# A change to a kernel

A Trainium2 kernel in Tile for eight cores. Each change is traced through the code before it is run; then its result is given, and at the end why.

## The inputs

From the reference program:

~~~python
kernel_name = 'mk_sandwich_d1_jaxref_r8_59b23c'
~~~

The reference program's inputs, by name, type and shape, before any split over the cores:

~~~text
L0_attn_x: bfloat16 [2, 1024, 128]
L0_attn_Wq: bfloat16 [128, 128]
L0_attn_Wk: bfloat16 [128, 128]
L0_attn_Wv: bfloat16 [128, 128]
L0_attn_Wg: bfloat16 [128, 128]
L0_attn_Wgk1: bfloat16 [128, 16]
L0_attn_Wgk2: bfloat16 [16, 128]
L0_attn_bgk2: bfloat16 [128]
L0_attn_gamma: bfloat16 [128]
L0_attn_beta: bfloat16 [128]
L0_attn_Wout: bfloat16 [128, 128]
L0_ffn_Wqkv: bfloat16 [6, 128, 3072]
L0_ffn_q_scale: bfloat16 [6, 64]
L0_ffn_k_scale: bfloat16 [6, 64]
L0_ffn_Wo: bfloat16 [6, 1024, 128]
L0_ffn_ln_g: bfloat16 [6, 128]
L0_ffn_ln_b: bfloat16 [6, 128]
L0_ffn_W1: bfloat16 [6, 128, 682]
L0_ffn_b1: bfloat16 [6, 682]
L0_ffn_W2: bfloat16 [6, 341, 128]
L0_ffn_b2: bfloat16 [6, 128]
~~~

## The kernel

This version passes the check below. Parts that the changes do not touch are left out, as marked.

~~~python
import numpy as np
import ml_dtypes
import concourse.tile as tile
from concourse import bass, mybir
A = mybir.AluOpType
AF = mybir.ActivationFunctionType
AX = mybir.AxisListType
BF = mybir.dt.bfloat16
F32 = mybir.dt.float32
NPB = ml_dtypes.bfloat16
DEPTH = 6
ENGINES = {"kb01.0": "ACT", "kb01.1": "ACT", "kb11.0": "ACT", "kb11.1": "ACT", "osb1.0": "ACT", "osb1.1": "ACT", "p1k01.0": "DVE", "p1k01.1": "DVE", "p1k11.0":
    "POOL", "p1k11.1": "POOL", "p1q1.0": "DVE", "p1q1.1": "DVE", "p1qs01.0": "DVE", "p1qs01.1": "POOL", "p1qs11.0": "DVE", "p1qs11.1": "DVE", "p2k1.0":
    "DVE", "p2k1.1": "DVE", "p2q1.0": "DVE", "p2q1.1": "POOL", "qb01.0": "ACT", "qb01.1": "ACT", "qb11.0": "DVE", "qb11.1": "DVE", "rb01.0": "DVE",
    "rb01.1": "DVE", "rb11.0": "ACT", "rb11.1": "ACT", "sqk1.0": "POOL", "sqk1.1": "DVE", "sqq1.0": "DVE", "sqq1.1": "POOL", "tab000.0": "POOL",
    "tab001.0": "POOL", "tab010.0": "DVE", "tab011.0": "DVE", "tab020.0": "POOL", "tab021.0": "POOL", "tab030.0": "DVE", "tab031.0": "POOL", "tab100.0":
    "DVE", "tab101.0": "POOL", "tab110.0": "DVE", "tab111.0": "POOL", "tab120.0": "DVE", "tab121.0": "POOL", "tab130.0": "POOL", "tab131.0": "POOL",
    "tab200.0": "DVE", "tab201.0": "POOL", "tab210.0": "POOL", "tab211.0": "POOL", "tab220.0": "POOL", "tab221.0": "DVE", "tab230.0": "DVE", "tab231.0":
    "POOL", "tab300.0": "POOL", "tab301.0": "POOL", "tab310.0": "POOL", "tab311.0": "POOL", "tab320.0": "DVE", "tab321.0": "POOL", "tab330.0": "POOL",
    "tab331.0": "DVE", "tab400.0": "POOL", "tab401.0": "DVE", "tab410.0": "DVE", "tab411.0": "DVE", "tab420.0": "POOL", "tab421.0": "POOL", "tab430.0":
    "POOL", "tab431.0": "POOL", "tab500.0": "DVE", "tab501.0": "DVE", "tab510.0": "DVE", "tab511.0": "POOL", "tab520.0": "DVE", "tab521.0": "DVE",
    "tab530.0": "POOL", "tab531.0": "DVE", "v4s1.0": "ACT", "v4s1.1": "DVE", "vb01.0": "ACT", "vb01.1": "ACT", "xf01.0": "POOL", "xf01.1": "POOL",
    "xf11.0": "POOL", "xf11.1": "DVE", "xs01.0": "POOL", "xs01.1": "POOL", "xs11.0": "POOL", "xs11.1": "POOL"}
ORDER = [int(z) for z in """
# ... lines 25 to 54 left out
NEG = -1.0e30
RS = 2.0 ** 20
def input_shard_spec():
    return {"L0_attn_x": (None, ("core_a", "core_b", "hbm"), None)}
def _tables():
    half = np.arange(0, 64, 2, dtype=np.float64)
    inv_freq = 1.0 / 10000.0 ** (half / 64)
    base = (half + 0.4 * 64) / (1.4 * 64)
    t = np.arange(-32, 128, dtype=np.float64)
    fr = inv_freq[:, None] * t[None, :]
    cos, sin = np.cos(fr), np.sin(fr)
    pw = base[:, None] ** ((t[None, :] - 48.0) / 16.0)
    rs = np.sqrt(RS)
    rep = lambda z: np.tile(z, (4, 1))
# ... lines 69 to 87 left out
def kernel(tc, ins, outs):
# ... lines 89 to 91 left out
    I = {k[3:]: v for k, v in ins.items()}
# ... lines 93 to 99 left out
    for e in range(2):
        selw[:, e, :] = -1.0 * ((p[:, None] // 32) == (e + 2 * (p[None, :] // 64)))
    delta = np.broadcast_to((p[:, None, None] % 32 == np.arange(32)[None, :, None]), (128, 32, 16))
    sels = np.zeros((128, 2, 32))
    selT = np.zeros((128, 2, 128))
# ... lines 105 to 111 left out
    for u in range(2):
        for e in range(2):
# ... lines 114 to 116 left out
            for c in range(4):
                hrep[32 * c + 2 * u + e, u, e, 64 * (c % 2):64 * (c % 2) + 64] = 1
    causal = (p[:, None] <= p[None, :]) * 1.0
    bdm = (p[:, None] // 8 == p[None, :] // 8) * 1.0
    cat = [("ident", ident), ("causal", causal), ("bdm", bdm), ("cm", cm), ("mean", np.full((128, 128), 1 / 128.0)), ("sels", sels),
           ("selT", selT), ("hsum", hsum), ("hrep", hrep), ("cq", cq), ("sq", sq_), ("ck", ck), ("sk", sk), ("selw", selw), ("delta", delta)]
# ... lines 123 to 128 left out
    NB = o
    cbig = nc.inline_tensor(bfc(np.concatenate([a.reshape(128, -1) for _, a in cat], 1)), name="cbig")
    lo = (p <= 63)[:, None] * np.ones((1, 128))
    f32c = np.concatenate([ident, (causal - lo) / 16.0, lo / 16.0, np.ones((128, 128)) / 16.0, (1 - lo) / 16.0], 1)
    cf32 = nc.inline_tensor(np.ascontiguousarray(f32c).astype(np.float32), name="cf32")
# ... lines 134 to 144 left out
    with es:
        cp = es.enter_context(tc.sbuf_pool(name="cst", bufs=1))
        wp2 = es.enter_context(tc.sbuf_pool(name="wts", bufs=1))
        ap_ = es.enter_context(tc.sbuf_pool(name="act", bufs=1))
        pp1 = es.enter_context(tc.psum_pool(name="ps1", bufs=2))
        pp2 = es.enter_context(tc.psum_pool(name="ps2", bufs=3))
        def bank(shape=None, dt=F32):
            return pp1.tile(shape or [128, 512], dt, name="bank", tag="bank")
        def bank2():
            return pp2.tile([128, 2, 512], F32, name="bank2", tag="bank2")
        nc.scalar.preload_act_table_set("natural_log_exp_and_others")
        cb = cp.tile([128, NB], BF, name="cb")
        cf = cp.tile([128, 640], F32, name="cf")
        cmk = cp.tile([128, 128], BF, name="cmk")
        fl = cp.tile([128, 64], F32, name="fl")
        x_tok = cp.tile([128, 2, 128], BF, name="x_tok")
        wst = cp.tile([128, 4, 128], BF, name="wst")
        wq1 = cp.tile([128, 128], BF, name="wq1")
        wout = cp.tile([128, 128], BF, name="wout")
        wgk1 = cp.tile([128, 16], BF, name="wgk1")
        wgk2 = cp.tile([16, 128], BF, name="wgk2")
        bgk = cp.tile([1, 128], BF, name="bgk")
        gb = cp.tile([128, 2, 128], BF, name="gb")
        nc.sync.dma_start(out=x_tok[:], in_=I["attn_x"][:, :, :].rearrange("a p f -> p a f"))
        nc.scalar.dma_start(out=wst[:, 0], in_=I["attn_Wk"][:, :])
        nc.scalar.dma_start(out=wst[:, 1], in_=I["attn_Wv"][:, :])
        nc.scalar.dma_start(out=wst[:, 3], in_=I["attn_Wg"][:, :])
        nc.scalar.dma_start(out=wq1[:], in_=I["attn_Wq"][:, :])
        nc.sync.dma_start(out=cb[:, 0:384], in_=cbig[:, 0:384])
        nc.sync.dma_start(out=wgk1[:], in_=I["attn_Wgk1"][:, :])
        nc.sync.dma_start(out=wgk2[:], in_=I["attn_Wgk2"][:, :])
        nc.sync.dma_start(out=bgk[:], in_=I["attn_bgk2"][:].rearrange("(a f) -> a f", a=1))
        nc.sync.dma_start(out=cf[:], in_=cf32[:, :])
        nc.sync.dma_start(out=fl[:], in_=cflag[bass.ds(pid, 1), :, :].rearrange("a p f -> (a p) f"))
        nc.sync.dma_start(out=gb[:, 0], in_=I["attn_gamma"][:].rearrange("(a f) -> a f", a=1).to_broadcast([128, 128]))
        nc.sync.dma_start(out=gb[:, 1], in_=I["attn_beta"][:].rearrange("(a f) -> a f", a=1).to_broadcast([128, 128]))
        nc.sync.dma_start(out=wout[:], in_=I["attn_Wout"][:, :])
        nc.sync.dma_start(out=cb[:, 384:NB], in_=cbig[:, 384:NB])
        def C(n):
            a, w = offs[n]
            return cb[:, a:a + w]
        idb = C("ident")
        idf = cf[:, 0:128]
        eps = cp.tile([128, 1], F32, name="eps")
        nc.vector.memset(eps[:], 1e-5)
        ones1 = cp.tile([1, 256], BF, name="ones1")
        nc.vector.memset(ones1[:], 1.0)
        vec = cp.tile([6, 3, 128], BF, name="vec")
        nc.sync.dma_start(out=vec[:, 0], in_=I["ffn_ln_g"][:, :])
        nc.sync.dma_start(out=vec[:, 1], in_=I["ffn_ln_b"][:, :])
        nc.sync.dma_start(out=vec[:, 2], in_=I["ffn_b2"][:, :])
        qsv = cp.tile([6, 4, 4, 32], BF, name="qsv")
        for n, nm in enumerate(("ffn_q_scale", "ffn_k_scale")):
            for xy in range(2):
                nc.sync.dma_start(out=qsv[:, 2 * n + xy, 0], in_=I[nm][:, 32 * xy:32 * xy + 32])
        b1r = cp.tile([1, 6, 683], BF, name="b1r")
        nc.gpsimd.memset(b1r[:, :, 682:683], 0.0)
        nc.sync.dma_start(out=b1r[:, :, 0:682], in_=I["ffn_b1"][:, :].rearrange("(a l) f -> a l f", a=1))
        vcol = cp.tile([128, 7, 6], F32, name="vcol")
        lnb_bf = cp.tile([128, 6], BF, name="lnb_bf")
        nc.sync.dma_start(out=cmk[:], in_=cmask[bass.ds(pid, 1), :, :].rearrange("a p f -> (a p) f"))
        every = ap_.tile([128, 8, 32], F32, name="every")
        hal = [[ap_.tile([128, 8, 34], BF, name=f"hal{l}_{a}") for a in range(2)] for l in range(6)]
        mid = [[ap_.tile([128, 8, 2], BF, name=f"mid{l}_{a}") for a in range(2)] for l in range(6)]
        fin = [ap_.tile([128, 8, 128], BF, name=f"fin{a}") for a in range(2)]
        flall = ap_.tile([128, 8, 2], F32, name="flall")
        outs_ = [every[:], flall[:]] + [t[:] for z in hal + mid + [fin] for t in z]
        coll = es.enter_context(tc.collective(replica_groups=[list(range(8))], shared_outs=outs_, sems=55))
        semi = [0]
        def bcast(dst, src):
            s = coll.sems[semi[0]]
            semi[0] += 1
            coll.remote_dma_broadcast_einops(dst, src, remote_sem=s, repeat="R p f -> S p R f")
            coll.wait_inc(s, 16, acquire=[dst])
        prev = (pid + 7) % 8
        WQ = [wp2.tile([128, 3072], BF, name=f"wqkv{i}") for i in range(3)]
        WO = [wp2.tile([128, 8, 128], BF, name=f"wo{i}") for i in range(3)]
        def weights(l):
            nc.sync.dma_start(out=WQ[l % 3][:], in_=I["ffn_Wqkv"][l])
            nc.sync.dma_start(out=WO[l % 3][:], in_=I["ffn_Wo"][l].rearrange("(c p) f -> p c f", p=128))
        def load(l):
            w1 = cp.tile([128, 683], BF, name=f"w1_{l}")
            w2 = cp.tile([128, 3, 128], BF, name=f"w2_{l}")
            nc.gpsimd.memset(w1[:, 682:683], 0.0)
            nc.sync.dma_start(out=w1[:, 0:682], in_=I["ffn_W1"][l])
            nc.sync.dma_start(out=w2[0:114, 0:2], in_=I["ffn_W2"][l, 0:228].rearrange("(c p) f -> p c f", p=114))
            nc.sync.dma_start(out=w2[0:113, 2], in_=I["ffn_W2"][l, 228:341])
            Ws[l].update(w1=w1, w2=w2, wqkv=WQ[l % 3], wo=WO[l % 3])
        Ws = [{} for _ in range(DEPTH)]
        for l in range(DEPTH):
            load(l)
            if l < 3:
                weights(l)
        sfl = cp.tile([1, 1], mybir.dt.int32, name="sfl")
        memo = {}
        def ct(sh, dt, name):
            if name not in memo:
                memo[name] = cp.tile(sh, dt, name=name)
            return memo[name]
        def at(sh, dt, name):
            if name not in memo:
                memo[name] = ap_.tile(sh, dt, name=name)
            return memo[name]
        def build(SAFE):
            ops = []
            ENG = {} if SAFE else ENGINES
            LAT = {"PE": 0.25, "DVE": 0.13, "ACT": 0.13, "POOL": 0.13, "SP": 2.2}
            def op(eng, dur, R, W, fn, lat=None, tab=None, alloc=(), nm="", alt=None):
                c = ENG.get(nm)
                if c and alt and c in alt:
                    eng, dur = c, alt[c]
                ops.append(dict(eng=eng, dur=dur, R=R, W=W, fn=fn, tab=tab, alloc=alloc, nm=nm, alt=alt,
                                lat=lat if lat is not None else LAT[eng]))
            VE = {"ACT": lambda o_, i_: nc.scalar.copy(o_, i_), "DVE": lambda o_, i_: nc.vector.tensor_copy(o_, i_), "POOL": lambda o_, i_: nc.gpsimd.tensor_copy(o_, i_)}
            EN = {"DVE": nc.vector, "POOL": nc.gpsimd}
            def ld(name, lat):
                op("SP", .02, [], ["*" + name], lambda: None, lat=lat, nm="ld_" + name + ".0")
            for name, lat in (("x", 0.1), ("cb0", 0.1), ("wgk", 0.3), ("cf", 1.0), ("w", 0.3), ("fl", 2.0), ("gb", 3.0), ("vec", 5.0), ("cb1", 5.0)) + tuple((f"ffw{l}", 9.0 + 5.0 * l) for l in range(DEPTH)):
                ld(name, lat)
            GP = {}
            def G(eng, dur, R, Wr, fn, nm, al=(), **kw):
                op(eng, dur, R.split(), Wr.split(), fn, alloc=[(p_, k) for p_, k in al], nm=nm, **kw)
            def t_wgk1():
                GP["wt"] = bank([128, 512], BF)
                nc.tensor.transpose(GP["wt"][0:16, 0:128], wgk1[:], idb)
# ... lines 270 to 272 left out
            def t_wgk2():
                GP["wt2"] = bank()
                nc.tensor.matmul(GP["wt2"][:, 0:128], wgk1T[:], wgk2[:])
# ... lines 276 to 278 left out
            def t_wpad():
                nc.gpsimd.memset(wpad[:], 0.0)
                nc.gpsimd.tensor_copy(wpad[:, 0, :, 0:8], wq1[:].rearrange("p (h d) -> p h d", h=16))
                nc.gpsimd.tensor_copy(wpad[:, 1, :, 0:8], wst[:, 0].rearrange("p (h d) -> p h d", h=16))
            G("POOL", 1.4, "*w", "wpad", t_wpad, "wpad.0")
            def t_qsv():
                for r in range(1, 4):
                    nc.vector.tensor_copy(qsv[:, :, r], qsv[:, :, 0])
            G("DVE", .3, "*vec", "qsv", t_qsv, "qsv.0")
            def t_vps():
                GP["v"] = bank()
                for n in range(3):
                    nc.tensor.matmul(GP["v"][:, 6 * n:6 * n + 6], vec[:, n], idb[0:6, 0:6])
                for n in range(4):
                    nc.tensor.matmul(GP["v"][:, 18 + 6 * n:24 + 6 * n], qsv[:, n].rearrange("p a b -> p (a b)"), idb[0:6, 0:6])
            G("PE", .4, "qsv *cb0", "P.v", t_vps, "vps.0", al=[("b1", "P.v")])
            def t_vcol():
                nc.vector.tensor_copy(vcol[:].rearrange("p a b -> p (a b)"), GP["v"][:, 0:42])
                nc.vector.tensor_copy(lnb_bf[:], vcol[:, 1, :])
# ... lines 298 to 301 left out
            def LN(a, n, R, src):
                def st():
                    nc.vector.bn_stats(lnst[a][n][:], src())
                    nc.vector.bn_aggr(lnmv[a][n][:], lnst[a][n][:])
                def rs():
                    nc.scalar.activation(lnr[a][n][:], lnmv[a][n][:, 1:2], AF.Ln, bias=eps[:])
                    nc.scalar.activation(lnr[a][n][:], lnr[a][n][:], AF.Exp, scale=-0.5)
                G("DVE", .3, R, f"mv{n}.{a}", st, f"lns{n}.{a}")
                G("ACT", .45, f"mv{n}.{a}", f"lr{n}.{a}", rs, f"lnr{n}.{a}", tab="e")
                return f" mv{n}.{a} lr{n}.{a} "
# ... lines 312 to 333 left out
            def gla_in(a):
                s_ = S2[a]
                K = lambda z: " " + " ".join(w if w[0] == "*" or w[-1] == "!" else f"{w}.{a}" for w in z.split())
                P = {}
# ... lines 338 to 340 left out
                def tr():
                    P["tp"] = bank([128, 512], BF)
                    nc.tensor.transpose(P["tp"][:, 0:128], xn[:, a], idb)
                G("PE", .1, K("xn *cb0"), pn("tp"), tr, f"tp.{a}", al=[("b1", pn("tp"))])
                G("ACT", .16, pn("tp"), K("xnT"), lambda: nc.scalar.copy(xnT[:, 128 * a:128 * a + 128], P["tp"][:, 0:128]), f"xnT.{a}")
                def pr():
                    P["bk"] = bank()
                    nc.tensor.matmul(P["bk"][:], xnT[:, 128 * a:128 * a + 128], wst[:].rearrange("p a b -> p (a b)"), start=True, stop=True)
                    nc.tensor.matmul(P["bk"][:, 256:384], ones1[:, 0:128], bgk[:], start=False, stop=True, skip_group_check=True)
                G("PE", .7, K("xnT *w") + " wst2", pn("bk"), pr, f"pbk.{a}", al=[("b1", pn("bk"))])
                def fab():
                    nc.scalar.activation(s_["ab"][:], P["bk"][:, 256:512], AF.Abs)
                    nc.scalar.activation(s_["ab"][:], s_["ab"][:], AF.Exp, scale=-1.0)
                    nc.scalar.activation(s_["ab"][:], s_["ab"][:], AF.Ln, bias=1.0)
                G("ACT", 1.2, pn("bk"), K("ab"), fab, f"ab.{a}", tab="e")
                G("DVE", .34, pn("bk") + K(" ab"), K("gl"), lambda: nc.vector.scalar_tensor_tensor(s_["gl"][:], P["bk"][:, 256:512], 0.0, s_["ab"][:], op0=A.min, op1=A.subtract), f"gl.{a}")
                def pg():
                    P["gm"] = bank()
                    for n in range(4):
                        nc.tensor.matmul(P["gm"][:, 128 * n:128 * n + 128], cf[:, 128 + 128 * n:256 + 128 * n], s_["gl"][:, 0:128])
                G("PE", 1.8, K("gl *cf"), pn("gm"), pg, f"gm.{a}", al=[("b1", pn("gm"))])
                G("DVE", .2, pn("bk"), K("kt"), lambda: nc.vector.tensor_copy(kt[:, a], P["bk"][:, 0:128]), f"kt.{a}", alt=None)
                G("DVE", .6, pn("gm"), K("gcl"), lambda: nc.vector.tensor_scalar(s_["gcl"][:], P["gm"][:], -80.0, 80.0, op0=A.max, op1=A.min), f"gcl.{a}")
                G("ACT", .2, K("gcl"), K("eneg"), lambda: nc.scalar.activation(s_["eneg"][:], s_["gcl"][:, 0:128], AF.Exp, scale=-1.0), f"eneg.{a}", tab="e")
                G("ACT", .41, K("gcl"), K("colf"), lambda: nc.scalar.activation(colf[:, a].rearrange("p a b -> p (a b)"), s_["gcl"][:, 128:512], AF.Exp), f"colf.{a}", tab="e")
                G("DVE", .2, pn("bk") + K(" eneg"), K("vw"), lambda: nc.vector.tensor_tensor(vw[:, a], P["bk"][:, 128:256], s_["eneg"][:], op=A.mult), f"vw.{a}")
                def psb():
                    P["sb"] = bank()
                    nc.tensor.matmul(P["sb"][:, 0:128], kt[:, a], vw[:, a])
# ... lines 370 to 376 left out
                def gsf():
                    for n in range(2):
                        nc.gpsimd.tensor_tensor(s_["gs"][:, n], silu[:, a], gb[:, n], op=A.mult)
# ... lines 380 to 382 left out
            G("DVE", .6, "sd0.0 sd1.0 sd0.1 sd1.1", "mine", lambda: nc.vector.tensor_reduce(mine[:].rearrange("p (n v) -> p n v", n=4), sd[:].rearrange("p a n (h v) -> p (a n) v h", h=16), axis=AX.X, op=A.add), "mine.0")
            G("POOL", .1, "mine", "every", lambda: bcast(every[:], mine[:]), "every.0", lat=1.3)
            for n in range(2):
                def pqk(n=n):
                    GP[f"qk{n}"] = bank2()
                    for g in range(4):
                        nc.tensor.matmul(GP[f"qk{n}"][:, g // 2, 256 * (g % 2):256 * (g % 2) + 256], wpad[:, n, 4 * g:4 * g + 4, :].rearrange("p a b -> p (a b)"), xnT[:])
                G("PE", .9, "wpad xnT.0 xnT.1", f"P.qk{n}", pqk, f"pqk{n}.0", al=[("b2", f"P.qk{n}")])
                G("ACT", .9, f"P.qk{n}", f"qkp{n}", lambda n=n: nc.scalar.copy(vb0_[:, n], GP[f"qk{n}"][:].rearrange("p a b -> p (a b)")), f"qkp{n}.0")
            def pqT():
                GP["qT"] = bank()
                nc.tensor.matmul(GP["qT"][:, 0:256], wq1[:], xnT[:])
            G("PE", .25, "*w xnT.0 xnT.1", "P.qT", pqT, "pqT.0", al=[("b1", "P.qT")])
            G("ACT", .26, "P.qT", "qT", lambda: nc.scalar.copy(qT[:], GP["qT"][:, 0:256]), "qT.0")
            def gla_mid(a):
                s_ = S2[a]
                am = s_["am"]
                P = {}
                pn = lambda n: f"P.{n}.{a}"
                for i2 in range(2):
                    def pam(i2=i2):
                        P[f"am{i2}"] = bank2()
                        for g in range(4):
                            for i in range(2):
                                ii = 2 * i2 + i
                                nc.tensor.matmul(P[f"am{i2}"][:, i, 128 * g:128 * g + 128], qkp[32 * ii:32 * ii + 32, 1, g, 128 * a:128 * a + 128], qkp[32 * ii:32 * ii + 32, 0, g, 128 * a:128 * a + 128], tile_position=(32 * ii, 0))
                    G("PE", .6, "qkp0 qkp1", pn(f"am{i2}"), pam, f"pam{i2}.{a}", al=[("b2", pn(f"am{i2}"))])
                    G("DVE", 1.14, pn(f"am{i2}") + " *cb0", f"am{i2}.{a}", lambda i2=i2: nc.vector.tensor_tensor(am[:, 2 * i2:2 * i2 + 2].rearrange("p i g t -> p (i g) t"), P[f"am{i2}"][:].rearrange("p i (g t) -> p (i g) t", g=4),
                        C("causal")[:, None, :].to_broadcast([128, 8, 128]), op=A.mult), f"am{i2}.{a}")
                def pob():
                    P["ob"] = bank()
                    for i in range(4):
                        for g in range(4):
                            h = 4 * g + i
                            nc.tensor.matmul(P["ob"][:, 8 * h:8 * h + 8], am[:, i, g], vw[:, a, 8 * h:8 * h + 8], start=True, stop=True)
# ... lines 418 to 421 left out
            def carry():
                evv = every[:].rearrange("p r (a n v) -> p n a v r", a=2, n=2)
                fb = lambda o_: fl[:, o_:o_ + 8][:, None, :].to_broadcast([128, 8, 8])
                for a in range(2):
                    nc.vector.tensor_tensor(dm[:, 0, a], evv[:, 1, a], fb(8), op=A.mult)
                    nc.vector.tensor_tensor(dm[:, 0, a], dm[:, 0, a], fb(16), op=A.add)
                    nc.vector.tensor_tensor(dm[:, 1, a], evv[:, 0, a], fb(24), op=A.mult)
                nc.vector.tensor_tensor_scan(sca[:].rearrange("p a v r -> p (a v r)"), dm[:, 0].rearrange("p a v r -> p (a v r)"),
                                             dm[:, 1].rearrange("p a v r -> p (a v r)"), 0.0, op0=A.mult, op1=A.add)
            G("DVE", 1.2, "every *fl", "sca", carry, "carry.0")
            def gla_out(a):
                s_ = S2[a]
                P = {}
                pn = lambda n: f"P.{n}.{a}"
                K = lambda z: " " + " ".join(w if w[0] == "*" else f"{w}.{a}" for w in z.split())
                def fsc():
                    nc.vector.tensor_tensor(s_["sin"][:].rearrange("p (h v) -> p h v", h=16), sca[:, a, :, 7][:, None, :].to_broadcast([128, 16, 8]), bdmb.rearrange("p (h v) -> p h v", h=16), op=A.mult)
                    nc.vector.tensor_tensor(s_["sc"][:], s_["sin"][:], colf[:, a, 0], op=A.mult)
                G("DVE", .4, "sca " + K("colf"), K("sc"), fsc, f"sc.{a}")
                def po():
                    P["o"] = bank()
                    nc.tensor.matmul(P["o"][:, 0:128], qT[:, 128 * a:128 * a + 128], s_["sc"][:])
                G("PE", .12, "qT " + K("sc"), pn("go"), po, f"pgo.{a}", al=[("b1", pn("go"))])
                def fog():
                    nc.vector.tensor_tensor(s_["og"][:], P["o"][:, 0:128], oin[:, a], op=A.add)
                    nc.vector.tensor_tensor(s_["og"][:], s_["og"][:], epos[:, a], op=A.mult)
                G("DVE", .4, pn("go") + K("oin epos"), K("og"), fog, f"og.{a}")
                d = LN(a, 1, K("og"), lambda: s_["og"][:])
                def fon():
                    nc.vector.scalar_tensor_tensor(s_["og"][:], s_["og"][:], lnmv[a][1][:, 0:1], s_["gs"][:, 0], op0=A.subtract, op1=A.mult)
                    nc.vector.scalar_tensor_tensor(s_["onb"][:], s_["og"][:], lnr[a][1][:], s_["gs"][:, 1], op0=A.mult, op1=A.add)
                G("DVE", .5, d + K("og gs"), K("onb"), fon, f"onb.{a}")
                def ptr():
                    P["t"] = bank([128, 512], BF)
                    nc.tensor.transpose(P["t"][:, 0:128], s_["onb"][:], idb)
                G("PE", .12, K("onb"), pn("gt"), ptr, f"pgt.{a}", al=[("b1", pn("gt"))])
                G("DVE", .13, pn("gt"), K("oT1"), lambda: nc.vector.tensor_copy(s_["oT1"][:], P["t"][:, 0:128]), f"oT1.{a}")
                def py():
                    P["y"] = bank()
                    nc.tensor.matmul(P["y"][:, 0:128], s_["oT1"][:], wout[:])
# ... lines 462 to 467 left out
                def ptx():
                    P["x"] = bank()
                    nc.tensor.transpose(P["x"][:, 0:128], s_["yn"][:], idf)
# ... lines 471 to 478 left out
            def prep(l):
                W = Ws[l]
                W["tq"] = ct([128, 2, 2, 128], BF, name=f"tq{l}")
                W["tk"] = ct([128, 2, 2, 160], BF, name=f"tk{l}")
                P = {}
                def pp_():
                    bk = P["b"] = bank()
                    nc.tensor.matmul(bk[0:1, 0:341], ones1[:, 0:1], b1r[:, l, 0:341], start=True, stop=False)
                    nc.tensor.matmul(bk[0:1, 0:341], lnb_bf[:, l:l + 1], W["w1"][:, 0:341], start=False, stop=True)
                    for c in range(3):
                        nc.tensor.matmul(bk[0:114, 400 + c:401 + c], b1r[:, l, 341 + 114 * c:455 + 114 * c], ones1[:, 0:1], start=True, stop=False)
                        nc.tensor.matmul(bk[0:114, 400 + c:401 + c], W["w1"][:, 341 + 114 * c:455 + 114 * c], lnb_bf[:, l:l + 1], start=False, stop=True)
                def pa_():
                    nc.vector.tensor_copy(b1e[:, l, 0:341], P["b"][0:1, 0:341])
                    nc.vector.tensor_copy(b1g[0:114, l], P["b"][0:114, 400:403])
# ... lines 494 to 498 left out
                        def tabf(nm_=nm_, tb_=tb_, v0=v0, n=n, xy=xy, sg=sg):
                            EN[ENG.get(f"tab{l}{n}{xy}.0", "POOL")].tensor_scalar(W[tb_][:, n % 2, xy], C(nm_), vcol[:, v0 + xy, l:l + 1], sg, op0=A.mult, op1=A.mult)
# ... lines 501 to 510 left out
            NOSYNC = mybir.DependencyInfo(mybir.DependencyClass.NoSync, mybir.DependencyReason.DATA)
            TT = [None, None]
            def tiles(a):
                T = f"_{a}"
# ... lines 515 to 531 left out
            def stream(l, a, W):
                t = TT[a]
                P = {}
# ... lines 535 to 539 left out
                wok = f"*wo{l % 3}"
                def O(eng, dur, R, Wr, fn, al=(), pr="", pw="", **kw):
                    al = [(pool, pk(n)) for pool, n in al]
                    base = (Wr.split() + ["P" + z for z in pw.split()])[0]
                    cnt[base] = cnt.get(base, 0) + 1
                    nm = f"{base}{cnt[base]}.{a}"
                    op(eng, dur, k_(R) + [pk(n) for n in pr.split()], k_(Wr) + [pk(n) for n in pw.split()], fn, alloc=al, nm=nm, **kw)
# ... lines 547 to 550 left out
                def halo():
                    hv = hal[l][a][:, bass.ds(prev, 1), :].rearrange("p a f -> p (a f)")
                    nc.vector.tensor_scalar(xs[:, 0:32], hv[:, 0:32], fl[:, 0:1], None, op0=A.mult)
                    nc.vector.tensor_scalar(xs[64:128, 32:33], hv[64:128, 32:33], fl[64:128, 0:1], None, op0=A.mult)
                O("DVE", .27, "hal", "xsh", halo)
                def proj(o_, n, c, r):
                    for i in range(4):
                        w0 = 1024 * n + 64 * (4 * (c // 2) + i) + 32 * (c % 2)
                        nc.tensor.matmul(o_[32 * i:32 * i + 32], W["wqkv"][:, w0:w0 + 32], r, tile_position=(0, 32 * i))
                XS = "xs0 xs1 xsh "
                kflat = fl3(kb[:])
                for hh in range(2):
                    def pk_(hh=hh):
                        bk = P[f"k{hh}"] = bank2()
                        for c in range(4):
                            proj(bk[:, c // 2, 160 * (c % 2):160 * (c % 2) + 160], 1, 4 * hh + c, xs[:, 0:160])
                    O("PE", .6, XS + wk, "", pk_, al=[("b2", f"k{hh}")], pw=f"k{hh}")
                    O("ACT", .58, "", f"kb{hh}", lambda hh=hh: VE[ech(f"kb{hh}1", "ACT")](kflat[:, 640 * hh:640 * hh + 640].rearrange("p (a b) -> p a b", a=2), P[f"k{hh}"][:, :, 0:320]),
                      pr=f"k{hh}", alt={"ACT": .58, "DVE": .79})
                qflat = fl3(qb[:])
                for hh in range(2):
                    def pq_(hh=hh):
                        bk = P[f"q{hh}"] = bank()
                        for c in range(4):
                            proj(bk[:, 128 * c:128 * c + 128], 0, 4 * hh + c, xs[:, 32:160])
                    O("PE", .48, XS + wk, "", pq_, al=[("b1", f"q{hh}")], pw=f"q{hh}")
                    O("ACT", .48, "", f"qb{hh}", lambda hh=hh: VE[ech(f"qb{hh}1", "ACT")](qflat[:, 512 * hh:512 * hh + 512], P[f"q{hh}"][:]),
                      pr=f"q{hh}", alt={"ACT": .48, "DVE": .65})
                sqk, sqq = t["sqk"], t["sqq"]
                O("DVE", .73, "kb0 kb1", "sqk", alt={"DVE": .73, "POOL": 2.7}, fn=lambda: EN[ech("sqk1", "DVE")].tensor_tensor(sqk[:], kb[:], kb[:], op=A.mult))
                O("DVE", .6, "qb0 qb1", "sqq", alt={"DVE": .6, "POOL": 2.15}, fn=lambda: EN[ech("sqq1", "DVE")].tensor_tensor(sqq[:], qb[:], qb[:], op=A.mult))
                def ssk():
                    P["ss"] = bank()
                    for xy in range(2):
                        for g in range(4):
                            nc.tensor.matmul(P["ss"][32 * g:32 * g + 32, 0:160], sels_[:, 1], sqk[:, g, xy], start=(xy == 0), stop=True,
                                             skip_group_check=xy > 0, tile_position=(0, 32 * g))
                def ssq():
                    for xy in range(2):
                        for g in range(4):
                            nc.tensor.matmul(P["ss"][32 * g:32 * g + 32, 32:160], sels_[:, 0], sqq[:, g, xy], start=False, stop=True,
                                             skip_group_check=True, tile_position=(0, 32 * g))
                O("PE", .3, "sqk", "", ssk, al=[("b1", "ss")], pw="ss")
                O("PE", .25, "sqq", "", ssq, pw="ss")
                ssb, rr, rb = t["ssb"], t["rr"], t["rb"]
                O("DVE", .23, "", "ssb", lambda: nc.vector.tensor_scalar(ssb[:], P["ss"][:, 0:160], 1e-24, None, op0=A.max), pr="ss")
                def lnexp():
                    nc.scalar.activation(ssb[:], ssb[:], AF.Ln, scale=RS)
                    return nc.scalar.activation(rr[:], ssb[:], AF.Exp, scale=-0.5)
                O("ACT", .6, "ssb", "rr", lnexp, tab="e")
                def prb():
                    P["rb0"] = bank2()
                    P["rb1"] = bank2()
                    for n in (1, 0):
                        for g in range(4):
                            o_ = P[f"rb{g // 2}"][:, g % 2, 0:160] if n == 1 else P[f"rb{g // 2}"][:, g % 2, 160:288]
                            nc.tensor.matmul(o_, selT_[32 * g:32 * g + 32, n], rr[32 * g:32 * g + 32, 0:160] if n == 1 else rr[32 * g:32 * g + 32, 32:160], tile_position=(32 * g, 0))
                O("PE", .35, "rr", "", prb, al=[("b2", "rb0"), ("b2", "rb1")], pw="rb0 rb1")
                for hh in range(2):
                    O("ACT", .55, "", f"rb{hh}", lambda hh=hh: VE[ech(f"rb{hh}1", "ACT")](rb[:, 2 * hh:2 * hh + 2], P[f"rb{hh}"][:, :, 0:288]), pr=f"rb{hh}", alt={"ACT": .55, "DVE": .72})
                qr, kr, p1q, p1k, p2q, p2k = t["p1q"], t["p1k"], t["p1q"], t["p1k"], t["p2q"], t["p2k"]
                tbb = lambda tb, n, N: tb[:, n].rearrange("p y t -> p (y t)")[:, None, :].to_broadcast([128, 4, 2 * N])
                O("DVE", .73, f"kb0 kb1 *tk{l}", "p1k", lambda: nc.vector.tensor_tensor(fl2(p1k[:]), fl2(kb[:]), tbb(W["tk"], 0, 160), op=A.mult))
                O("DVE", .73, f"kb0 kb1 *tk{l}", "p2k", alt={"DVE": .73, "POOL": 2.7}, fn=lambda: EN[ech("p2k1", "DVE")].tensor_tensor(fl2(p2k[:]), fl2(kb[:]), tbb(W["tk"], 1, 160), op=A.mult))
                for xy in range(2):
                    O("POOL", 1.35, "p2k p1k", f"p1k{xy}", alt={"POOL": 1.35, "DVE": .4}, fn=lambda xy=xy: EN[ech(f"p1k{xy}1", "POOL")].tensor_tensor(p1k[:, :, xy], p1k[:, :, xy], p2k[:, :, 1 - xy], op=A.add))
                O("DVE", .6, f"qb0 qb1 *tq{l}", "p1q", alt={"DVE": .6, "POOL": 2.15}, fn=lambda: EN[ech("p1q1", "DVE")].tensor_tensor(fl2(p1q[:]), fl2(qb[:]), tbb(W["tq"], 0, 128), op=A.mult))
                O("DVE", .6, f"qb0 qb1 *tq{l}", "p2q", alt={"DVE": .6, "POOL": 2.15}, fn=lambda: EN[ech("p2q1", "DVE")].tensor_tensor(fl2(p2q[:]), fl2(qb[:]), tbb(W["tq"], 1, 128), op=A.mult))
                for xy in range(2):
                    O("DVE", .34, "p2q p1q", f"p1qs{xy}", alt={"POOL": 1.1, "DVE": .34}, fn=lambda xy=xy: EN[ech(f"p1qs{xy}1", "DVE")].tensor_tensor(p1q[:, :, xy], p1q[:, :, xy], p2q[:, :, 1 - xy], op=A.add))
                O("DVE", .6, "rb0 rb1", "p1q p1qs0 p1qs1", lambda: nc.vector.tensor_tensor(qr[:], p1q[:], rb[:, :, None, 160:288].to_broadcast([128, 4, 2, 128]), op=A.mult))
                O("DVE", .73, "rb0 rb1", "p1k p1k0 p1k1", lambda: nc.vector.tensor_tensor(kr[:], p1k[:], rb[:, :, None, 0:160].to_broadcast([128, 4, 2, 160]), op=A.mult))
                vb = t["vb"]
                v4 = t["v4"]
                def pv():
                    bk = P["v0"] = bank2()
                    for nn in range(2):
                        nc.tensor.matmul(bk[:, nn], xs[:, 0:128], W["wqkv"][:, 2048 + 512 * nn:2560 + 512 * nn])
                def pv4():
                    bk = P["v4"] = bank()
                    for hg in range(4):
                        nc.tensor.matmul(bk[32 * hg:32 * hg + 32, 0:256], xs[:, 128:160], W["wqkv"][:, 2048 + 256 * hg:2304 + 256 * hg], tile_position=(0, 32 * hg))
                def vdma():
                    nc.sync.dma_start(out=vb[0:96, 1], in_=vb[32:128, 0])
                def vdma4():
                    for hg in range(4):
                        nc.sync.dma_start(out=vb[96:128, 1, 256 * hg:256 * hg + 256], in_=v4[32 * hg:32 * hg + 32, :])
                O("PE", .45, XS + wk + " qb1", "", pv4, al=[("b1", "v4")], pw="v4")
                O("ACT", .27, "", "v4s", lambda: VE[ech("v4s1", "ACT")](v4[:], P["v4"][:, 0:256]), pr="v4", alt={"ACT": .27, "DVE": .39})
                O("SP", .3, "v4s", "vb14", vdma4, lat=2.5)
                O("PE", .86, XS + wk + " qb1", "", pv, al=[("b2", "v0")], pw="v0")
                O("ACT", .9, "", "vb0", lambda: VE[ech("vb01", "ACT")](vb[:, 0], P["v0"][:].rearrange("p a b -> p (a b)")), pr="v0", alt={"ACT": .9, "DVE": 1.19})
                O("SP", .1, "vb0", "vb1", vdma, lat=2.8)
                if SAFE:
                    mx = at([128, 16], BF, name=f"mx_{a}")
                    dg = at([128, 32, 16], BF, name=f"dg_{a}")
                    dgv = dg[:].rearrange("p q (i g) -> p i g q", i=4)
                    mkq = cmk[:, 0:64]
                    for i2 in range(2):
                        def psq(i2=i2):
                            bk = P[f"sq{i2}"] = bank2()
                            bv = [bk[:, ii, 0:256].rearrange("p (g k) -> p g k", g=4) for ii in range(2)]
                            for ii in range(2):
                                nc.tensor.matmul(bv[ii], idb, mkq[:, None, :].to_broadcast([128, 4, 64]), start=True, stop=True)
                            for g in range(4):
                                for xy in range(2):
                                    for w in range(4):
                                        for ii in range(2):
                                            i = 2 * i2 + ii
                                            nc.tensor.matmul(bv[ii][32 * w:32 * w + 32, g, :], qr[32 * i:32 * i + 32, g, xy, 32 * w:32 * w + 32],
                                                             kr[32 * i:32 * i + 32, g, xy, 32 * w:32 * w + 64], start=False, stop=True, skip_group_check=True, tile_position=(32 * i, 32 * w))
                        O("PE", 2.0, "p1q p1k", "", psq, al=[("b2", f"sq{i2}")], pw=f"sq{i2}")
                        O("DVE", .6, "", f"mx{i2}", lambda i2=i2: nc.vector.tensor_reduce(mx[:, 8 * i2:8 * i2 + 8].rearrange("p (i g) -> p i g", i=2), P[f"sq{i2}"][:, :, 0:256].rearrange("p i (g k) -> p i g k", g=4), axis=AX.X, op=A.max), pr=f"sq{i2}")
                    O("DVE", .4, "mx0 mx1", "dg", lambda: nc.vector.tensor_tensor(dg[:], mx[:][:, None, :].to_broadcast([128, 32, 16]), C("delta").rearrange("p (q h) -> p q h", q=32), op=A.mult))
                pt = t["pt"]
                for i2 in range(2):
                    nm = f"s{i2}"
                    def pm(nm=nm):
                        bk = P[nm] = bank2()
                        for ii in range(2):
                            nc.tensor.matmul(bk[:, ii, 0:256].rearrange("p (w g q) -> p w g q", w=2, g=4), idb, mkt[:, :, None, :].to_broadcast([128, 2, 4, 32]), start=True, stop=True)
                    def pst(nm=nm, i2=i2):
                        bk = P[nm]
                        bv = [bk[:, ii, 0:256].rearrange("p (w g q) -> p w g q", w=2, g=4) for ii in range(2)]
                        if SAFE:
                            for ii in range(2):
                                for e in range(2):
# ... lines 678 to 686 left out
                    O("PE", .43, "rr", "", pm, al=[("b2", nm)], pw=nm)
                    O("PE", .7, "p1q p1k" + (" dg" if SAFE else ""), "", pst, pw=nm)
                    O("ACT", .48, "", f"pt{i2}", lambda nm=nm, i2=i2: nc.scalar.activation(pt[:, 2 * i2:2 * i2 + 2].rearrange("p i w g q -> p i (w g q)"), P[nm][:, :, 0:256], AF.Exp), pr=nm, tab="e")
                rec, lns, rs2 = t["rec"], t["lns"], t["rs2"]
                oTs = rs2
                for i2 in range(2):
                    def phs(i2=i2):
                        if i2 == 0:
                            P["hs"] = bank()
                        for e in range(2):
                            for i in range(2 * i2, 2 * i2 + 2):
                                nc.tensor.matmul(P["hs"][32 * i:32 * i + 32, 0:128], hsum_[:, e], pt[:, i, e].rearrange("p g q -> p (g q)"),
                                                 start=(e == 0), stop=(e == 1), tile_position=(0, 32 * i))
                    O("PE", .27, f"pt{i2}", "", phs, al=[("b1", "hs")] if i2 == 0 else (), pw="hs")
                def lnr():
                    nc.scalar.activation(lns[:], P["hs"][:, 0:128], AF.Ln)
                    return nc.scalar.activation(rec[:], lns[:], AF.Exp, scale=-1.0)
                O("ACT", .52, "", "rec lns", lnr, pr="hs", tab="e")
                if not SAFE:
                    def fmacc():
                        if l == 0:
                            nc.gpsimd.tensor_tensor(macc[a][:], lns[:], lns[:], op=A.mult)
                        else:
                            nc.gpsimd.tensor_tensor(lns[:], lns[:], lns[:], op=A.mult)
                            nc.gpsimd.tensor_tensor(macc[a][:], lns[:], macc[a][:], op=A.add)
                    O("POOL", .7, "rec", "macc lns", fmacc)
                for j in range(2):
                    def ppv(j=j):
                        if j == 0:
                            P["o"] = bank2()
                        bov = [P["o"][:, u].rearrange("p (j w g q) -> p j w g q", j=2, w=2, g=4) for u in range(2)]
                        for e in range(2):
                            for g in range(4):
                                for b in range(2):
                                    for u in range(2):
                                        h = 4 * g + 2 * j + b
                                        nc.tensor.matmul(bov[u][64 * b:64 * b + 64, j, e, g, :], vb[64 * u:64 * u + 64, e, 64 * h:64 * h + 64],
                                                         pt[64 * u:64 * u + 64, 2 * j + b, e, g, :], tile_position=(64 * u, 64 * b))
# ... lines 725 to 728 left out
                def phr():
                    P["hr0"] = bank()
                    P["hr1"] = bank()
                    for u in range(2):
                        for e in range(2):
                            for j in range(2):
                                o_ = 256 * u + 128 * e
                                nc.tensor.matmul(P[f"hr{j}"][:, o_:o_ + 128], hrep_[64 * j:64 * j + 64, u, e], rec[64 * j:64 * j + 64, :], tile_position=(64 * j, 0))
# ... lines 737 to 740 left out
                    def pwo(j=j):
                        if j == 0:
                            P["ya"] = bank()
                        for g in range(4):
                            nc.tensor.matmul(P["ya"][:, 0:128], W["wo"][:, 2 * g + j], ov_[:, j, g], start=(g == 0 and j == 0), stop=(g == 3 and j == 1))
# ... lines 746 to 748 left out
                O("DVE", .14, "xT", "xf1", alt={"DVE": .14, "POOL": .3, "ACT": .16}, fn=lambda: VE[ech("xf11", "DVE")](xf[64:128, 2:130], xT[a][64:128, :]))
                O("POOL", .1, "xf1", "mid", lambda: bcast(mid[l][a][:], xf[:, 128:130]), lat=1.15)
                O("DVE", .14, "xT", "xf0", alt={"DVE": .14, "POOL": .3, "ACT": .16}, fn=lambda: VE[ech("xf01", "DVE")](xf[0:64, 1:129], xT[a][0:64, :]))
                def mhalo():
                    mv_ = mid[l][a][:, bass.ds(prev, 1), :].rearrange("p a f -> p (a f)")
                    nc.vector.tensor_scalar(xf[64:128, 1:2], mv_[64:128, 1:2], fl[64:128, 0:1], None, op0=A.mult)
                O("DVE", .13, "mid", "xfh", mhalo)
                sqx, vl, rsr, xnf, hf, gg = t["sqx"], t["vl"], t["rsr"], t["xnf"], t["hf"], t["gg"]
                def pcm():
                    P["bc"] = bank()
                    nc.tensor.matmul(P["bc"][:, 0:128], C("cm"), xf[:, 1:129])
                O("PE", .12, "xf0 xf1 xfh", "", pcm, al=[("b1", "bc")], pw="bc")
                O("ACT", .16, "", "sqx", lambda: nc.scalar.activation(sqx[:], P["bc"][:, 0:128], AF.Square), pr="bc")
                def pvar():
                    nc.tensor.matmul(P["bc"][:, 128:256], C("mean"), sqx[:], start=False, stop=True, skip_group_check=True)
                O("PE", .12, "sqx", "", pvar, pw="bc2", al=())
                def lnv():
                    nc.scalar.activation(vl[:], P["bc"][:, 128:256], AF.Ln, bias=eps[:])
                    return nc.scalar.activation(rsr[:], vl[:], AF.Exp, scale=-0.5)
                O("ACT", .58, "", "rsr", lnv, pr="bc bc2", tab="e")
                O("DVE", .26, "rsr", "xnf", lambda: nc.vector.scalar_tensor_tensor(xnf[:], P["bc"][:, 0:128], vcol[:, 0, l:l + 1], rsr[:], op0=A.mult, op1=A.mult), pr="bc")
                def pb1():
                    bk = P["ff"] = bank2()
                    for c in range(3):
                        nc.tensor.matmul(bk[0:114, 0, 128 * c:128 * c + 128], b1e[:, l, 114 * c:114 * c + 114], ones1[:, 0:128], start=(c == 0), stop=True, skip_group_check=c > 0)
                O("PE", .4, f"xf1 *prep{l}", "", pb1, al=[("b2", "ff")], pw="ff")
                for half in (1, 0):
                    def pw1(half=half):
                        for c in range(3):
                            o_ = 341 * half + 114 * c
                            nc.tensor.matmul(P["ff"][0:114, half, 128 * c:128 * c + 128], W["w1"][:, o_:o_ + 114], xnf[:], start=(half == 1 and c == 0), stop=True, skip_group_check=(half == 0 or c > 0))
                    O("PE", .38, "xnf", "", pw1, pw=f"ff ff{half}" if False else f"ff{half}", pr="ff")
                def gel():
                    for c in range(3):
                        nc.scalar.activation(gg[0:114, c], P["ff"][0:114, 1, 128 * c:128 * c + 128], AF.Gelu, bias=b1g[0:114, l, c:c + 1])
                O("ACT", .72, "", "gg", gel, pr="ff ff1", tab="g")
                O("DVE", .47, "gg", "hf", lambda: nc.vector.tensor_tensor(hf[0:114].rearrange("p c t -> p (c t)"), P["ff"][0:114, 0, 0:384], gg[0:114].rearrange("p c t -> p (c t)"), op=A.mult), pr="ff ff0")
                def pw2():
                    P["yb"] = bank()
                    for c in range(3):
                        n_ = 114 if c < 2 else 113
                        nc.tensor.matmul(P["yb"][:, 0:128], W["w2"][0:n_, c], hf[0:n_, c], start=(c == 0), stop=(c == 2))
                O("PE", .35, "hf", "", pw2, al=[("b1", "yb")], pw="yb")
                O("DVE", .26, "", "xT", lambda: nc.vector.scalar_tensor_tensor(xT[a][:], P["yb"][:, 0:128], vcol[:, 2, l:l + 1], xT[a][:], op0=A.add, op1=A.add), pr="yb")
            if not SAFE:
                macc = [ct([128, 128], F32, name=f"macc{a}") for a in range(2)]
                mflag = ct([128, 2], F32, name="mflag")
                mrow = ct([128, 1], F32, name="mrow")
                mall = ct([1, 1], F32, name="mall")
            for a in range(2):
                TT[a] = tiles(a)
            for l in range(DEPTH):
                if l >= 1 and l + 2 < DEPTH:
                    op("SP", .3, [], [f"*wqkv{(l + 2) % 3}", f"*wo{(l + 2) % 3}"], lambda l=l: weights(l + 2), lat=5.0, nm="w")
                for a in range(2):
                    stream(l, a, Ws[l])
            if not SAFE:
                for a in range(2):
                    G("DVE", .2, f"macc.{a}", f"mfl.{a}", lambda a=a: nc.vector.tensor_reduce(mflag[:, a:a + 1], macc[a][:], axis=AX.X, op=A.max), f"mfl.{a}")
                G("POOL", .1, "mfl.0 mfl.1", "flall", lambda: bcast(flall[:], mflag[:]), "flall.0", lat=1.3)
                G("DVE", .13, "flall", "mrow", lambda: nc.vector.tensor_reduce(mrow[:], flall[:].rearrange("p r f -> p (r f)"), axis=AX.X, op=A.max), "mrow.0")
                def pfl():
                    GP["fl"] = bank()
                    nc.tensor.transpose(GP["fl"][0:1, 0:128], mrow[:], idf)
                G("PE", .2, "mrow", "P.fl", pfl, "pfl.0", al=[("b1", "P.fl")])
                def mfin():
                    nc.vector.tensor_reduce(mall[:], GP["fl"][0:1, 0:128], axis=AX.X, op=A.max)
                    nc.vector.tensor_scalar(sfl[:], mall[:], 1900.0, None, op0=A.is_le)
                G("DVE", .3, "P.fl", "sfl", mfin, "sfl.0")
            ofin = ct([128, 2, 128], BF, name="ofin")
            def last(a):
                P = {}
                yn = S2[a]["yn"]
                def pt_():
                    P["f"] = bank()
                    nc.tensor.transpose(P["f"][:, 0:128], xT[a][:], idf)
                G("PE", .45, f"xT.{a}", f"P.fin.{a}", pt_, f"pfin.{a}", al=[("b1", f"P.fin.{a}")])
                d = LN(a, 4, f"P.fin.{a}", lambda: P["f"][:, 0:128])
                G("DVE", .32, d + f"P.fin.{a}", f"fyn.{a}", lambda: nc.vector.tensor_scalar(yn[:], P["f"][:, 0:128], lnmv[a][4][:, 0:1], lnr[a][4][:], op0=A.subtract, op1=A.mult), f"fyn.{a}")
                G("DVE", .2, f"fyn.{a} x1.{a}", f"ofin.{a}", lambda: nc.vector.tensor_tensor(ofin[:, a], yn[:], x1[:, a], op=A.add), f"ofin.{a}")
                G("POOL", .1, f"ofin.{a}", f"fin.{a}", lambda: bcast(fin[a][:], ofin[:, a]), f"fin.{a}", lat=1.5)
            for a in range(2):
                last(a)
            return ops
        ET = mybir.EngineType
        def emit(ops, order):
            cur = "e"
            nc.scalar.preload_act_table_set("natural_log_exp_and_others")
            for i in order:
                o = ops[i]
                if o["tab"] and o["tab"] != cur:
                    cur = o["tab"]
                    if cur == "e":
                        nc.scalar.preload_act_table_set("natural_log_exp_and_others")
                o["fn"]()
        def store():
            for a in range(2):
                for hh in range(2):
                    eng = nc.sync if hh == 0 else nc.scalar
                    eng.dma_start(out=out[a].rearrange("(r p) f -> p r f", r=8)[:, 4 * hh:4 * hh + 4], in_=fin[a][:, 4 * hh:4 * hh + 4])
        fast = build(False)
        slow = build(True)
        with tc.manual_schedule(engines={ET.PE, ET.Activation, ET.DVE, ET.Pool}):
            emit(fast, ORDER)
        bounded = nc.values_load(sfl[0:1, 0:1], min_val=0, max_val=1)
        with tc.If(bounded > 0) as cmp:
            store()
        with cmp.Else():
            for l in range(3):
                weights(l)
            emit(slow, range(len(slow)))
            store()
~~~

## The check

Each version is built for the chip and then run in the instruction-level simulator with its race detector on. The run must end, and the outputs must be finite and agree with the reference within bounds. A version can fail by a data race, a semaphore race, a deadlock, NaN or inf, wrong values, a read of memory that it has not written, or a refusal by the build. The simulator fills memory that was never written with NaN and refuses most reads of bytes that still belong to an earlier tile. Tile gives a tile its slot at its first write; tiles of one tag take their slots in the order in which the code first writes them, while other ready work may be reordered; a deadlock over slots is found when the kernel is built.

## Change 1, to the kernel above

~~~diff
--- before.py
+++ after.py
@@ -813,7 +813,7 @@
                 G("PE", .2, "mrow", "P.fl", pfl, "pfl.0", al=[("b1", "P.fl")])
                 def mfin():
                     nc.vector.tensor_reduce(mall[:], GP["fl"][0:1, 0:128], axis=AX.X, op=A.max)
-                    nc.vector.tensor_scalar(sfl[:], mall[:], 1900.0, None, op0=A.is_le)
+                    nc.vector.tensor_scalar(sfl[:], mall[:], -1.0, None, op0=A.is_le)
                 G("DVE", .3, "P.fl", "sfl", mfin, "sfl.0")
             ofin = ct([128, 2, 128], BF, name="ofin")
             def last(a):
~~~

### Trace

1. The diff has one hunk, in `mfin`: the scalar of `nc.vector.tensor_scalar(sfl[:], mall[:], 1900.0, None, op0=A.is_le)` becomes `-1.0`. It touches `sfl` ([1,1] int32) and through it `bounded` and `tc.If(bounded > 0)`. No shape, tag, bank or semaphore line changes.

2. Value of `sfl`. `macc` starts as `lns * lns` at l = 0, and layers 1 to 5 each add another square. `mflag`, `flall`, `mrow` and `mall` are maxima or a transpose of it, so `mall` >= 0. Then `mall <= -1.0` is false and `sfl` is 0. The load's `min_val=0, max_val=1` admits 0. The immediate is an fp32 constant as before, so the operand is legal.

3. Consequence: `bounded > 0` is false on every core, and the `cmp.Else()` body runs: `weights(0..2)`, all of `slow`, then `store()`. Both arms were already emitted in the earlier version, so slots, space and instruction rules of the Else arm do not change. What may be new is executing it.

4. Do cores take different branches and starve a broadcast? Each core would compute 0 whatever its data, so all eight enter Else. Every slow broadcast has eight senders.

5. Are there enough semaphores, and are they fresh? `bcast` takes `coll.sems[semi[0]]` when `o["fn"]()` runs. Fast uses: `every` 1, `hal` and `mid` 6 x 2 x 2 = 24, `flall` 1, `fin` 2, total 28 (indices 0 to 27); the `hal` call sits in elided lines, but one per stream is what `hal{l}_{a}` implies. Slow has no `flall`: 1 + 24 + 2 = 27, indices 27 + 1 = 28 to 54. The sum is 55, which equals `sems=55`. No slow wait can be met by a fast increment.

6. Can a slow remote write to `every` land while a peer still reads the fast `every`? A core enters Else only after its `flall` wait, which needs all eight peers' `mflag`. A peer's `mflag` follows layer 5 `macc`, which depends through the streams on `xT`, `gla_out` and `carry`, the reader of `every`. So the peer's read precedes its flall send, and that send precedes the write.

7. The same question for `hal`, `mid` and `fin`. `mid[5]` and `fin` may still be in fast use at a peer when `flall` is sent. The slow `mid` write comes only after slow `carry`, which waits for `every` from all cores. A core sends slow `every` from inside Else, and Tile schedules an If block as a discrete unit, after that core's fast stream. By the time any slow `hal`, `mid` or `fin` is written, all eight peers have sent from Else. The fast `fin` and slow `fin` writes are separated likewise by waits on their own semaphores.

8. Are the inputs of the slow pass still intact? `WQ`/`WO` hold layers 3, 4, 5 after fast. Else begins with `weights(l)` for 0 to 2, and `weights(l + 2)` at l = 1, 2, 3 brings 3, 4, 5 again into `l % 3`. Tile tracks that reuse. `w1_{l}`, `w2_{l}`, `cb`, `cf`, `wq1` and `b1r` are loaded once, the first two with a tile per layer. `wpad`, `qsv` copies, `vcol`, and `tq`/`tk` are rebuilt from untouched sources. `xT` accumulates in place; its initial write sits in elided `gla_out` lines after `ptx`, which slow emits again. `macc` is not needed.

9. Slow numerics. `psq` writes `cmk` through `idb` with `start=True`, then adds 64-column blocks; the last key slice is 32*3 + 64 = 160, the width of `kr`. Each `ii` has its own bank, one 32-row tile position per bank. `mx` is reduced over k for 2 x 4 heads, both `mx0` and `mx1` filled before `dg`. Subtraction of a rounded maximum cancels between `pt` and the sum `hs`. The rest of `pst` for SAFE is left out and not judged; `_masks` likewise.

10. Activation tables: slow `emit` preloads the exp set again, and the switch back from gelu is explicit. `VE[ech(...)]` falls back to defaults; POOL defaults touch SBUF tiles only (`p1k`, broadcasts), so no PSUM operand reaches that engine.

11. Weighing: the comparison only selects the safe softmax, a complete path with its own semaphores and reloaded weights. The riskiest access is the slow remote write into `every`, closed by `bcast(flall[:], mflag[:])` with its `wait_inc`. The residual risk is in the unseen `pst` lines. The forecast is a pass, with a longer run.

Verdict before the run: it passes the check (chance of passing: 83 in 100).

### Result

The version failed with a data race.

~~~text
concourse.bass_interp.WorkerRaceCondition: Worker process crashed during simulation: 1 (exit code 1), 2 (exit code 1), 3 (exit code 1), 4 (exit code 1), 5 (exit code 1), 6 (exit code 1), 7 (exit code 1), 8 (exit code 1)
Worker 1 raised bass_rust.RaceCondition: Multi-core race on fin0_188: prior op issued by core 7, current op issued by core 7 (detected on core 0)
WRITE(fin0_188) without proper synchronization with prior op WRITE(fin0_188) that updates collective_26_88 to 16, but this WRITE only waited on collective_26_88 >= 0.
Prior Instruction I-5664 :  PL RemoteDMABroadcastHostgenTriggerAnt wait:S[DVE_88]>=384 out=[dt.bfloat16@fin0_188_set:[[1024, 128], [1, 1024]]] in=[dt.bfloat16@ofin_391_set:[[256, 128], [1, 128]]] contiguous_bytes=256 remote_sem=127 remote_sem_name=collective_26_88 local_sem_update=SyncUpdate(sync_type='semaphore', id=171, ant_name='DMAHOSTGEN3_88', update_mode='sem-add-imm', update_value=16, update_reg=None) src_stride_d=0 src_stride_i=262144 src_stride_j=0 dst_stride_s=256 dst_stride_i=262144 dst_stride_j=0 dim_i=128 dim_j=1 dst_shared=False cce=0 cce_dtype=0 replica_group_size=8 port_peer_on [cut]
Current Instruction I-12670 :  PL RemoteDMABroadcastHostgenTriggerAnt wait:S[DVE_88]>=804 out=[dt.bfloat16@fin0_188_set:[[1024, 128], [1, 1024]]] in=[dt.bfloat16@ofin_391_set:[[256, 128], [1, 128]]] contiguous_bytes=256 remote_sem=154 remote_sem_name=collective_53_88 local_sem_update=SyncUpdate(sync_type='semaphore', id=170, ant_name='DMAHOSTGEN2_88', update_mode='sem-add-imm', update_value=16, update_reg=None) src_stride_d=0 src_stride_i=262144 src_stride_j=0 dst_stride_s=256 dst_stride_i=262144 dst_stride_j=0 dim_i=128 dim_j=1 dst_shared=False cce=0 cce_dtype=0 replica_group_size=8 port_peer [cut]
Prior Instruction Traceback:
File "kernel.py", line 852, in kernel
emit(fast, ORDER)
File "kernel.py", line 843, in emit
o["fn"]()
File "kernel.py", line 829, in <lambda>
G("POOL", .1, f"ofin.{a}", f"
~~~

## Trying a fix

On core 0, the detector reports two writes of `fin0_188`, both sent by core 7: I-5664, the fast `fin` broadcast on `collective_26_88`, and I-12670, the slow one on `collective_53_88`. The second has only `collective_26_88 >= 0` behind it, where 16 is needed. The scalar `-1.0` makes `sfl` 0, so `cmp.Else()` runs `slow` after `fast`, and both passes write `fin`. `coll.wait_inc(s, 16, acquire=[dst])` holds the receiver's later accesses of `fin`; none precedes its slow `every`, `hal` and `mid` sends. Core 7 therefore never learns that its fast write has landed on core 0. `fin1` has the same gap. A repair can put the receiver's full fast `fin` counts before its slow sends. Blocking those two waits does this for both tiles without new buffers.

~~~diff
--- before.py
+++ after.py
@@ -212,9 +212,9 @@
         coll = es.enter_context(tc.collective(replica_groups=[list(range(8))], shared_outs=outs_, sems=55))
         semi = [0]
-        def bcast(dst, src):
+        def bcast(dst, src, hold=False):
             s = coll.sems[semi[0]]
             semi[0] += 1
             coll.remote_dma_broadcast_einops(dst, src, remote_sem=s, repeat="R p f -> S p R f")
-            coll.wait_inc(s, 16, acquire=[dst])
+            coll.wait_inc(s, 16, acquire=[dst], block_collective=hold)
         prev = (pid + 7) % 8
         WQ = [wp2.tile([128, 3072], BF, name=f"wqkv{i}") for i in range(3)]
@@ -827,5 +827,5 @@
                 G("DVE", .32, d + f"P.fin.{a}", f"fyn.{a}", lambda: nc.vector.tensor_scalar(yn[:], P["f"][:, 0:128], lnmv[a][4][:, 0:1], lnr[a][4][:], op0=A.subtract, op1=A.mult), f"fyn.{a}")
                 G("DVE", .2, f"fyn.{a} x1.{a}", f"ofin.{a}", lambda: nc.vector.tensor_tensor(ofin[:, a], yn[:], x1[:, a], op=A.add), f"ofin.{a}")
-                G("POOL", .1, f"ofin.{a}", f"fin.{a}", lambda: bcast(fin[a][:], ofin[:, a]), f"fin.{a}", lat=1.5)
+                G("POOL", .1, f"ofin.{a}", f"fin.{a}", lambda: bcast(fin[a][:], ofin[:, a], not SAFE), f"fin.{a}", lat=1.5)
             for a in range(2):
                 last(a)
~~~

Each core now waits on Pool for all 16 of a fast `fin` broadcast before it sends slow `every`. Every peer's `carry` waits for that send, and its slow `fin` follows. All cores share one emission order and send before they wait, so a cycle is unlikely. The semaphore total stays 55 and no tile is added. The remaining risks are how the Pool wait fits the manual schedule, and a second fault in the slow pass, whose `pst` is partly left out. Chance of passing: 77 in 100.

The patched version passed the check.

The run confirms that two blocking waits remove the race, and no second fault shows in the slow pass; the patched version was not run on a chip. The patch cures the fault and keeps `-1.0`. It gives up an overlap: the waits run in the fast pass, so they hold the collective's later sends, between the two `fin` broadcasts too, even where the If arm would follow. No other printed place needs mending.

## Why change 1 failed

The message shows what is missing here: the slow remote write over the fast remote write of `fin0_188` must follow the receiver's wait for it. Before the change the If arm ran: `store()` read `fin`, and no slow write executed.

Reordering would need the fast write to stay in flight through the slow pass. `store()` waits for both counts. Those counts do not order the two writes, so the order is really missing, but neither the printed code nor the message shows harm on a chip.

The trace in hindsight. Step 7 failed: "The fast `fin` and slow `fin` writes are separated likewise by waits on their own semaphores." It assumed that `wait_inc` executes a wait. By default it is a declaration that binds later local accesses of `acquire=[dst]`, and searching the printed lines for readers of `fin` finds only `store()`, after the slow sends.

Its earlier sentence, that all peers have sent from Else, shows at most that the fast sends were issued, not that they landed on core 0. `mid` differs: `mhalo` reads it in the fast pass, so its count is waited for.

Step 11 names the wrong access as the riskiest and leaves the residual risk only in `pst`. The slow write into `every` is closed, as step 6 says: a peer's `carry` comes before its `flall` send, and the read of `flall` that feeds `sfl` waits for the count before Else is entered. The open access was `fin`.

Step 5 recounts correctly: 28 + 27 = 55, and the message's 26 and 53 are 27 apart. The patched version still has the `-1.0` and passes, which supports the trace's other closures in the simulator.

To carry over. When a change makes a fallback arm run after a pass that already broadcast into the same shared buffers, find for each buffer, on each receiver, a local access that waits for the first count, or a wait that really executes. It must come before a send or signal of that receiver which orders the second write of every sender. A `wait_inc` with `acquire=` alone executes no wait by default; here it orders nothing before the slow sends.
